# Encoder prologue: which weight-split steps use the first-load wait and trigger the reload of the raw QK and FFN weights

A Trainium2 kernel in raw Bass, reviewed for correctness before it was run.

## The reference

~~~python
import numpy as np
import jax
import jax.numpy as jnp
def _softmax(x, axis=-1):
    return jax.nn.softmax(x, axis=axis)
def _gelu(x):
    return jax.nn.gelu(x, approximate=True)
def _silu(x):
    return jax.nn.silu(x)
def _sigmoid(x):
    return jax.nn.sigmoid(x)
def _layernorm(x, axis=-1, eps=1e-05):
    m = jnp.mean(x, axis=axis, keepdims=True)
    v = jnp.var(x, axis=axis, keepdims=True)
    return (x - m) / jnp.sqrt(v + eps)
def _scatter_add(tgt, idx, src, axis=0):
    return tgt.at[idx].add(src)
def _segment_sum(src, seg, n):
    return jax.ops.segment_sum(src, seg, n)
kernel_name = 'mk_early_fusion_embed_d1_tok_img768_r4_b86a06'
def setup_inputs(seed: int=0):
    np.random.seed(seed)
    _w = jnp.asarray
    def _rec_inputs():
        import jax
        import jax.numpy as jnp
        _rk = jax.random.key(seed)
        x = -0.00016672 + 0.999947 * jax.random.normal(jax.random.fold_in(_rk, 1), (8, 3, 112, 112), jnp.float32)
        x_txt = jax.random.randint(jax.random.fold_in(_rk, 51), (8, 512), 0, 31983, jnp.int32)
        return (x, x_txt)
    x, x_txt = _rec_inputs()
    def _L0_tok_setup():
        import jax, jax.numpy as jnp
        import numpy as np
        P = 16
        EPS = 1e-05
        def _patchify(x):
            B, C, H, W = x.shape
            x = x.reshape(B, C, H // P, P, W // P, P)
            x = x.transpose(0, 2, 4, 1, 3, 5)
            return x.reshape(B, H // P * (W // P), C * P * P)
        key = jax.random.key(seed)
        k1, k2, k3 = jax.random.split(key, 3)
        dim = 192
        patch_dim = 3 * P * P
        x = jax.random.normal(k1, (64, 3, 96, 96), dtype=jnp.float32)
        W_proj = jax.random.normal(k2, (dim, patch_dim), dtype=jnp.float32) * (1.0 / np.sqrt(patch_dim))
        b_proj = jax.random.normal(k3, (dim,), dtype=jnp.float32) * 0.01
        gamma = jnp.ones((dim,), dtype=jnp.float32)
        beta = jnp.zeros((dim,), dtype=jnp.float32)
        return {'x': x, 'W_proj': W_proj, 'b_proj': b_proj, 'gamma': gamma, 'beta': beta}
    _L0_tok_all = _L0_tok_setup()
    _L0_tok_in = {k: v for k, v in _L0_tok_all.items() if k in ('W_proj', 'b_proj', 'gamma', 'beta')}
    del _L0_tok_all
    def _L0_txt_setup():
        import jax, jax.numpy as jnp
        import numpy as np
        NUM_HEADS = 12
        LN_EPS = 1e-05
        def _pe(seq_len, d_model):
            pos = np.arange(seq_len, dtype=np.float32)[:, None]
            div = np.exp(np.arange(0, d_model, 2, dtype=np.float32) * (-np.log(10000.0) / d_model))
            pe = np.zeros((seq_len, d_model), dtype=np.float32)
            pe[:, 0::2] = np.sin(pos * div)
            pe[:, 1::2] = np.cos(pos * div)
            return jnp.asarray(pe)
        def _ln(x, g, b):
            m = jnp.mean(x, axis=-1, keepdims=True)
            v = jnp.mean(jnp.square(x - m), axis=-1, keepdims=True)
            return (x - m) * jax.lax.rsqrt(v + LN_EPS) * g + b
        key = jax.random.key(seed)
        B, S, V, D, L, F = (8, 128, 8000, 192, 4, 768)
        ks = jax.random.split(key, 8)
        sc = 0.02
        return {'x_ids': jax.random.randint(ks[0], (B, S), 0, V), 'emb': jax.random.normal(ks[1], (V, D), jnp.float32) * sc, 'Wq': jax.random.normal(ks[2], (L, D, D), jnp.float32) * sc, 'bq': jnp.zeros((L, D), jnp.float32), 'Wk': jax.random.normal(ks[3], (L, D, D), jnp.float32) * sc, 'bk': jnp.zeros((L, D), jnp.float32), 'Wv': jax.random.normal(ks[4], (L, D, D), jnp.float32) * sc, 'bv': jnp.zeros((L, D), jnp.float32), 'Wo': jax.random.normal(ks[5], (L, D, D), jnp.float32) * sc, 'bo': jnp.zeros((L, D), jnp.float32), 'g1': jnp.ones((L, D), jnp.float32), 'bn1': jnp.zeros((L, D), jnp.float32), 'W1': jax.random.normal(ks[6], (L, D, F), jnp.float32) * sc, 'bw1': jnp.zeros((L, F), jnp.float32), 'W2': jax.random.normal(ks[7], (L, F, D), jnp.float32) * sc, 'bw2': jnp.zeros((L, D), jnp.float32), 'g2': jnp.ones((L, D), jnp.float32), 'bn2': jnp.zeros((L, D), jnp.float32)}
    _L0_txt_all = _L0_txt_setup()
    _L0_txt_in = {k: v for k, v in _L0_txt_all.items() if k in ('emb', 'Wq', 'bq', 'Wk', 'bk', 'Wv', 'bv', 'Wo', 'bo', 'g1', 'bn1', 'W1', 'bw1', 'W2', 'bw2', 'g2', 'bn2')}
    del _L0_txt_all
    def _L0_attn_setup():
        import jax, jax.numpy as jnp
        import numpy as np
        B, N, D, H, DH = (64, 197, 192, 12, 64)
        MASK_VAL = -987654321.0
        key = jax.random.key(seed)
        k1, k2, k3 = jax.random.split(key, 3)
        x = jax.random.normal(k1, (B, N, D), dtype=jnp.float32)
        W_qkv = jax.random.normal(k2, (3 * H * DH, D), dtype=jnp.float32) * 0.02
        scale = jnp.full((H,), DH ** (-0.5), dtype=jnp.float32)
        W_out = jax.random.normal(k3, (D, H * DH), dtype=jnp.float32) * 0.02
        b_out = jnp.zeros((D,), dtype=jnp.float32)
        return {'x': x, 'W_qkv': W_qkv, 'scale': scale, 'W_out': W_out, 'b_out': b_out}
    _L0_attn_all = _L0_attn_setup()
    _L0_attn_in = {k: v for k, v in _L0_attn_all.items() if k in ('W_qkv', 'scale', 'W_out', 'b_out')}
    del _L0_attn_all
    def _L0_ffn_setup():
        import jax, jax.numpy as jnp
        import numpy as np
        NUM_EXPERTS = 8
        TOP_K = 2
        INIT_STD = 0.02
        key = jax.random.key(seed)
        k = jax.random.split(key, 6)
        B, S, D, F, E = (2, 512, 192, 768, NUM_EXPERTS)
        hidden_states = jax.random.normal(k[0], (B, S, D), dtype=jnp.float32)
        gate_w = jax.random.normal(k[1], (D, E), dtype=jnp.float32) * (1.0 / np.sqrt(D))
        w_up = jax.random.normal(k[2], (E, D, F), dtype=jnp.float32) * INIT_STD
        b_up = jnp.zeros((E, F), dtype=jnp.float32)
        w_down = jax.random.normal(k[3], (E, F, D), dtype=jnp.float32) * INIT_STD
        b_down = jnp.zeros((E, D), dtype=jnp.float32)
        return {'hidden_states': hidden_states, 'gate_w': gate_w, 'w_up': w_up, 'b_up': b_up, 'w_down': w_down, 'b_down': b_down}
    _L0_ffn_all = _L0_ffn_setup()
    _L0_ffn_in = {k: v for k, v in _L0_ffn_all.items() if k in ('gate_w', 'w_up', 'b_up', 'w_down', 'b_down')}
    del _L0_ffn_all
    return {'x': x, 'x_txt': x_txt, 'L0_tok_W_proj': _L0_tok_in['W_proj'], 'L0_tok_b_proj': _L0_tok_in['b_proj'], 'L0_tok_gamma': _L0_tok_in['gamma'], 'L0_tok_beta': _L0_tok_in['beta'], 'L0_txt_emb': _L0_txt_in['emb'], 'L0_txt_Wq': _L0_txt_in['Wq'], 'L0_txt_bq': _L0_txt_in['bq'], 'L0_txt_Wk': _L0_txt_in['Wk'], 'L0_txt_bk': _L0_txt_in['bk'], 'L0_txt_Wv': _L0_txt_in['Wv'], 'L0_txt_bv': _L0_txt_in['bv'], 'L0_txt_Wo': _L0_txt_in['Wo'], 'L0_txt_bo': _L0_txt_in['bo'], 'L0_txt_g1': _L0_txt_in['g1'], 'L0_txt_bn1': _L0_txt_in['bn1'], 'L0_txt_W1': _L0_txt_in['W1'], 'L0_txt_bw1': _L0_txt_in['bw1'], 'L0_txt_W2': _L0_txt_in['W2'], 'L0_txt_bw2': _L0_txt_in['bw2'], 'L0_txt_g2': _L0_txt_in['g2'], 'L0_txt_bn2': _L0_txt_in['bn2'], 'L0_attn_W_qkv': _L0_attn_in['W_qkv'], 'L0_attn_scale': _L0_attn_in['scale'], 'L0_attn_W_out': _L0_attn_in['W_out'], 'L0_attn_b_out': _L0_attn_in['b_out'], 'L0_ffn_gate_w': _L0_ffn_in['gate_w'], 'L0_ffn_w_up': _L0_ffn_in['w_up'], 'L0_ffn_b_up': _L0_ffn_in['b_up'], 'L0_ffn_w_down': _L0_ffn_in['w_down'], 'L0_ffn_b_down': _L0_ffn_in['b_down']}
def reference(x, x_txt, L0_tok_W_proj, L0_tok_b_proj, L0_tok_gamma, L0_tok_beta, L0_txt_emb, L0_txt_Wq, L0_txt_bq, L0_txt_Wk, L0_txt_bk, L0_txt_Wv, L0_txt_bv, L0_txt_Wo, L0_txt_bo, L0_txt_g1, L0_txt_bn1, L0_txt_W1, L0_txt_bw1, L0_txt_W2, L0_txt_bw2, L0_txt_g2, L0_txt_bn2, L0_attn_W_qkv, L0_attn_scale, L0_attn_W_out, L0_attn_b_out, L0_ffn_gate_w, L0_ffn_w_up, L0_ffn_b_up, L0_ffn_w_down, L0_ffn_b_down):
    import jax
    import jax.numpy as jnp
    def _L0_tok_ref(x, W_proj, b_proj, gamma, beta):
        import jax, jax.numpy as jnp
        import numpy as np
        P = 16
        EPS = 1e-05
        def _patchify(x):
            B, C, H, W = x.shape
            x = x.reshape(B, C, H // P, P, W // P, P)
            x = x.transpose(0, 2, 4, 1, 3, 5)
            return x.reshape(B, H // P * (W // P), C * P * P)
        patches = _patchify(x)
        y = jnp.einsum('bnp,dp->bnd', patches, W_proj) + b_proj
        mean = jnp.mean(y, axis=-1, keepdims=True)
        var = jnp.var(y, axis=-1, keepdims=True)
        y = (y - mean) * jax.lax.rsqrt(var + EPS)
        return y * gamma + beta
    def _L0_txt_ref(x_ids, emb, Wq, bq, Wk, bk, Wv, bv, Wo, bo, g1, bn1, W1, bw1, W2, bw2, g2, bn2):
        import jax, jax.numpy as jnp
        import numpy as np
        NUM_HEADS = 12
        LN_EPS = 1e-05
        def _pe(seq_len, d_model):
            pos = np.arange(seq_len, dtype=np.float32)[:, None]
            div = np.exp(np.arange(0, d_model, 2, dtype=np.float32) * (-np.log(10000.0) / d_model))
            pe = np.zeros((seq_len, d_model), dtype=np.float32)
            pe[:, 0::2] = np.sin(pos * div)
            pe[:, 1::2] = np.cos(pos * div)
            return jnp.asarray(pe)
        def _ln(x, g, b):
            m = jnp.mean(x, axis=-1, keepdims=True)
            v = jnp.mean(jnp.square(x - m), axis=-1, keepdims=True)
            return (x - m) * jax.lax.rsqrt(v + LN_EPS) * g + b
        B, S = x_ids.shape
        D = emb.shape[1]
        H = NUM_HEADS
        dk = D // H
        h = emb[x_ids] + _pe(S, D)
        def layer(h, p):
            wq, bq_, wk, bk_, wv, bv_, wo, bo_, g1_, bn1_, w1, b1_, w2, b2_, g2_, bn2_ = p
            def heads(y):
                return y.reshape(B, S, H, dk).transpose(0, 2, 1, 3)
            q = heads(h @ wq + bq_)
            k = heads(h @ wk + bk_)
            v = heads(h @ wv + bv_)
            scores = jnp.einsum('bhqd,bhkd->bhqk', q, k) / jnp.sqrt(jnp.float32(dk))
            attn = jax.nn.softmax(scores, axis=-1)
            o = jnp.einsum('bhqk,bhkd->bhqd', attn, v)
            o = o.transpose(0, 2, 1, 3).reshape(B, S, D)
            h = _ln(h + o @ wo + bo_, g1_, bn1_)
            ff = jax.nn.relu(h @ w1 + b1_) @ w2 + b2_
            h = _ln(h + ff, g2_, bn2_)
            return (h, None)
        h, _ = jax.lax.scan(layer, h, (Wq, bq, Wk, bk, Wv, bv, Wo, bo, g1, bn1, W1, bw1, W2, bw2, g2, bn2))
        return h
    def _L0_attn_ref(x, W_qkv, scale, W_out, b_out):
        import jax, jax.numpy as jnp
        import numpy as np
        B, N, D, H, DH = (64, 197, 192, 12, 64)
        MASK_VAL = -987654321.0
        b, n, _ = x.shape
        h, d = (H, DH)
        qkv = x @ W_qkv.T
        q, k, v = jnp.split(qkv, 3, axis=-1)
        def split_heads(t):
            return t.reshape(b, n, h, d).transpose(0, 2, 1, 3)
        q, k, v = (split_heads(q), split_heads(k), split_heads(v))
        dots = jnp.einsum('bhid,bhjd->bhij', q, k) * scale[None, :, None, None]
        diag = jnp.eye(n, dtype=bool)
        dots = jnp.where(diag[None, None], MASK_VAL, dots)
        attn = jax.nn.softmax(dots, axis=-1)
        out = jnp.einsum('bhij,bhjd->bhid', attn, v)
        out = out.transpose(0, 2, 1, 3).reshape(b, n, h * d)
        return out @ W_out.T + b_out
    def _L0_ffn_ref(hidden_states, gate_w, w_up, b_up, w_down, b_down):
        import jax, jax.numpy as jnp
        import numpy as np
        NUM_EXPERTS = 8
        TOP_K = 2
        INIT_STD = 0.02
        B, S, D = hidden_states.shape
        E = gate_w.shape[1]
        x = hidden_states.reshape(-1, D)
        T = x.shape[0]
        logits = x @ gate_w
        probs = jax.nn.softmax(logits, axis=-1)
        top_w, top_i = jax.lax.top_k(probs, TOP_K)
        combine = jnp.zeros((T, E), dtype=x.dtype).at[jnp.arange(T)[:, None], top_i].add(top_w)
        h = jax.nn.gelu(jnp.einsum('td,edf->tef', x, w_up) + b_up, approximate=False)
        y = jnp.einsum('tef,efd->ted', h, w_down) + b_down[None, :, :]
        out = jnp.einsum('ted,te->td', y, combine)
        return out.reshape(B, S, D)
    h = _L0_tok_ref(x, L0_tok_W_proj, L0_tok_b_proj, L0_tok_gamma, L0_tok_beta)
    h = jnp.concatenate([h, _L0_txt_ref(x_txt, L0_txt_emb, L0_txt_Wq, L0_txt_bq, L0_txt_Wk, L0_txt_bk, L0_txt_Wv, L0_txt_bv, L0_txt_Wo, L0_txt_bo, L0_txt_g1, L0_txt_bn1, L0_txt_W1, L0_txt_bw1, L0_txt_W2, L0_txt_bw2, L0_txt_g2, L0_txt_bn2)], axis=1)
    h = h + _L0_attn_ref(_layernorm(h, axis=-1), L0_attn_W_qkv, L0_attn_scale, L0_attn_W_out, L0_attn_b_out)
    h = h + _L0_ffn_ref(_layernorm(h, axis=-1), L0_ffn_gate_w, L0_ffn_w_up, L0_ffn_b_up, L0_ffn_w_down, L0_ffn_b_down)
    return h
_drawn_inputs = setup_inputs
def setup_inputs(seed=0):
    import zlib
    import numpy as np
    out = dict(_drawn_inputs(seed))
    spreads = {'L0_tok_gamma': (1.0, 0.2),
     'L0_tok_beta': (0.0, 0.355),
     'L0_txt_bq': (0.0, 0.8),
     'L0_txt_bk': (0.0, 0.8),
     'L0_txt_bv': (0.0, 0.1),
     'L0_txt_bo': (0.0, 0.1),
     'L0_txt_g1': (1.0, 0.2),
     'L0_txt_bn1': (0.0, 0.1),
     'L0_txt_bw1': (0.0, 0.1),
     'L0_txt_bw2': (0.0, 0.1),
     'L0_txt_g2': (1.0, 0.2),
     'L0_txt_bn2': (0.0, 0.1),
     'L0_attn_scale': (0.125, 0.6),
     'L0_attn_b_out': (0.0, 0.1),
     'L0_ffn_b_up': (0.0, 0.632),
     'L0_ffn_b_down': (0.0, 0.1)}
    factors = {'L0_tok_b_proj': 8.0, 'L0_txt_Wq': 8.0, 'L0_txt_Wk': 8.0}
    for name, (base, spread) in spreads.items():
        noise = np.random.default_rng([zlib.crc32(name.encode()), seed]).standard_normal(out[name].shape)
        drawn = base * np.exp(spread * noise) if base else spread * noise
        out[name] = jnp.asarray(drawn.astype(out[name].dtype))
    for name, factor in factors.items():
        out[name] = (out[name] * factor).astype(out[name].dtype)
    return out
~~~

## The kernel before

This version failed with a data race:

~~~text
RaceCondition: Single-core race (core 0)
READ(wqk) without proper synchronization with prior op WRITE(wqk) that updates wqk_in to 80, but this READ only waited on wqk_in >= 64. The prior op is SDMA packets on HWDGE queue of SP (qSPDynamicHW) engines 0,1,2,3,4,5,6,7,8,9,10,11,12,13,14,15 (#28 on engine 0).
Prior Instruction I-5870 :  SP DMACopy wait:S[pool]>=18 out=[dt.float32@wqk_set:[[768, 96], [1, 384]]] in=[dt.float32@in_wqk_set:[[768, 96], [1, 384]]] queue=qSPDynamicHW mode=Copy oob_is_err=True cce_op=AluOpType.bypass single_packet=False ant_dge_precooked=True  update:S[wqk_in]+=16
Current Instruction I-5352 :  PL TensorCopy out=[dt.float32r@wqk_hi_set:[[768, 128], [1, 768]]] in=[dt.float32@wqk_set:[[768, 128], [1, 768]]]  update:S[pool]++1
~~~

Parts that the change does not touch are left out, as marked.

~~~python
import numpy as np
import concourse.bass as bass
from concourse import mybir
from contextlib import ExitStack
F32 = mybir.dt.float32
F32R = mybir.dt.float32r
BF16 = mybir.dt.bfloat16
I32 = mybir.dt.int32
U32 = mybir.dt.uint32
ALU = mybir.AluOpType
ACT = mybir.ActivationFunctionType
AX = mybir.AxisListType.X
B, IMG, TXT, D = 8, 49, 512, 192
N = IMG + TXT
P = 128
KC = 96
EPS = 1e-5
LAYERS, H1, DK = 4, 12, 16
FF = 768
H2, DH = 12, 64
EXPERTS = 8
VOCAB = 8000
BIG = 987654321.0
BASE = 16
# ... lines 25 to 29 left out
RING = 3
def spread(main, side):
    out, done = [], 0
    for i, step in enumerate(main):
        out.append(step)
        due = len(side) * (i + 1) // len(main)
        out, done = out + side[done:due], due
    return out
class Counts:
# ... lines 39 to 44 left out
    def total(self, name):
        return len(self.tables[name])
    def end(self):
        return {name: self.start[name] + self.total(name) for name in self.tables}
# ... lines 49 to 61 left out
class Region:
    def __init__(self, stage, past, steps, base, turn0, free, looped=False):
        self.stage, self.names, added = stage, stage.names, stage.added
        self.steps, self.turn0, self.looped, self.base, self.skip = steps, turn0, looped, base, len(past)
        every = self.every = past + steps
        self.where, self.sums = {}, {n: [0] for n in self.names}
# ... lines 68 to 103 left out
ORDER = "jeehemehememhmepemhemheepheejeppmemememmfepmmfefmjmpjemmfmffefmepemfemfmmpmfmfjjfp"
JOBS = ("tx", "qk", "v", "max", "maxt", "exp", "nt", "ot", "wo", "ft", "f1", "f2")
ON_ACT = ("tx", "qk", "maxt", "exp", "ev", "ot", "ft", "f1")
ON_DVE = ("qk", "v", "max", "nt", "wo", "ft", "f2")
PARTS = {"v": 2, "wo": 2, "f1": 2, "f2": 4}
GROUP = 2
def half_steps(s, without=""):
# ... lines 111 to 120 left out
    for k in ORDER:
# ... lines 122 to 124 left out
        if step == ("qk", 1, 2) and not set("jw") & set(without):
            out.append(("split", "wqk"))
        if step == ("f1", 1, 2, 1) and not set("fw") & set(without):
            out.append(("split", "w1"))
        if step[0] == "ln" and step[2] == 2 and "r" not in without:
            out.append(("res", o))
# ... lines 131 to 137 left out
AHEAD = ([("split", "wqk", 0)] + stream(0, "j")[:1] + [("image", 0)] + stream(0, "j")[1:] + stream(1, "jw")[:1] + [("image", 1)]
         + stream(1, "jw")[1:4] + [("image", 2)] + stream(1, "jw")[4:] + [("split", "w1", 0), ("res", 0)]
         + [("words", b) for b in range(2, B)] + stream(1, "m"))
FIRST = half_steps(0, "hf") + half_steps(1)
BODY = half_steps(0) + half_steps(1)
FINAL = half_steps(0, "j") + half_steps(1, "mjr")
CLOSE = stream(0, "hf")
def added(name, step):
    kind = step[0]
    if name == "pool":
        if kind == "split":
            return 2
        return {"tx": 3, "wo": 2, "f2": 2, "res": 1, "ln": 3 if kind == "ln" and step[2] == 1 else 2}.get(kind, 0) * last_part(step)
# ... lines 151 to 160 left out
def encoder_phase(nc, dram, tokens):
    TURNS = LAYERS * B // 2
    start = {n: BASE for n in Encoder.names}
    R_AHEAD = Region(Encoder, [], AHEAD, start, -1, range(RING))
    R_FIRST = Region(Encoder, AHEAD, FIRST, R_AHEAD.end(), 0, range(RING))
    R_SECOND = Region(Encoder, AHEAD + FIRST, BODY, R_FIRST.end(), 1, range(RING))
    R_LOOP = Region(Encoder, BODY, BODY, R_SECOND.end(), 2, R_SECOND.free_at_start, looped=True)
    assert R_LOOP.free_at_start == R_LOOP.free_at_end == R_SECOND.free_at_start
    LOOPS = TURNS - 3
    after_loop = {n: R_LOOP.base[n] + LOOPS * R_LOOP.total(n) for n in Encoder.names}
    R_FINAL = Region(Encoder, BODY, FINAL, after_loop, TURNS - 1, R_LOOP.free_at_start)
    R_CLOSE = Region(Encoder, BODY + FINAL, CLOSE, R_FINAL.end(), TURNS, R_LOOP.free_at_start)
    with ExitStack() as ctx:
        sb = lambda n, s, d=F32: ctx.enter_context(nc.sbuf_tensor(n, s, d))
        sem = lambda n: ctx.enter_context(nc.semaphore(n))
# ... lines 176 to 215 left out
        ring = [ctx.enter_context(nc.psum_tensor(f"ring{i}", [P, 2, 512], F32)) for i in range(RING)]
        acc = [ctx.enter_context(nc.psum_tensor(f"acc{i}", [P, 512], F32)) for i in range(2)]
        qk_dram = [nc.dram_tensor(f"qk_scratch{s}", [2, 2 * D, TXT], F32, kind="Internal").ap() for s in range(2)]
# ... lines 219 to 235 left out
        CHUNKS = ((P, slice(0, P)), (D - P, slice(P, D)))
        IT, IR = B * IMG // 98, 98
# ... lines 238 to 254 left out
        def _(pe):
# ... lines 256 to 263 left out
            def steps(R, it):
                for now, step in enumerate(R.steps):
                    kind, s = step[0], step[1]
                    if step == ("image", 0):
                        pe.wait_ge(patches_in, 48)
                        for i in range(IT):
# ... lines 270 to 272 left out
                            last.then_inc(tok_mm, 1)
                    if kind in ("ev", "ln", "res", "split", "image", "words"):
                        continue
                    if kind != "pv":
# ... lines 277 to 363 left out
                    elif kind == "f1":
                        m, j = step[2:]
                        if m == 0 and j == 0:
                            pe.wait_ge(b1_in, per_turn(R, it, 16, 16 - 16 * s))
                            await_step(pe, R, it, "dve", ("ft", s), now)
                            await_step(pe, R, it, "pool", ("split", "both" if R is R_FIRST else "w1"), now)
                        f = P * (2 * m + j)
                        last = product(buf[:, j, :], w1, slice(f, f + P), h1T_hi, h1T_lo)
# ... lines 372 to 498 left out
                    if kind not in ON_DVE or not last_part(step):
                        continue
                    buf = ring[R.buffer[now]]
                    if kind == "qk":
                        m = step[2]
                        v.wait_ge(act, R.done(it, "act", step, now + 1))
                        nc.vector.scalar_tensor_tensor(qk_lo[:, m, :], buf[:, 0, :], bqk[:, m:m + 1],
                                                       qk_hi[:, m, :].bitcast(F32), ALU.add, ALU.subtract).then_inc(dve, 1)
                        continue
                    if kind == "ft":
                        v.wait_ge(act, R.done(it, "act", step, now + 1))
                        nc.vector.tensor_tensor(h1T_lo[:, :], buf[:, 0, :], h1T_hi[:, 0, :].bitcast(F32), ALU.subtract)
                        nc.vector.tensor_tensor(h1T_hi[D - P:P, 1, :], buf[0:D - P, 1, :], h1T_hi[0:D - P, 1, :].bitcast(F32),
                                                ALU.subtract).then_inc(dve, 1)
                        continue
                    v.wait_ge(mm, R.done(it, "mm", step, now + 1))
                    if kind == "nt":
                        a = step[2]
                        if R is R_FIRST and a == 0:
                            v.wait_ge(tok_stored, 16 * (B - 4))
                        heads = buf[:, :, 0:H1 * 32].rearrange("p a (h d) -> p a h d", d=32)
                        link(nc.vector.reciprocal(inv[:, 2 * a:2 * a + 2, :], heads[:, :, :, DK]))
                        nc.vector.tensor_tensor(o[:, 2 * a:2 * a + 2, :].rearrange("p a (h d) -> p a h d", d=DK),
                                                heads[:, :, :, 0:DK],
                                                inv[:, 2 * a:2 * a + 2, :].rearrange("p a (h d) -> p a h d", d=1).to_broadcast([P, 2, H1, DK]),
                                                ALU.mult).then_inc(dve, 1)
                    elif kind == "v":
                        nc.vector.tensor_tensor(
                            vals[s][:, :, :, 0:DK].rearrange("p (a b) h d -> p a (b h) d", a=2),
                            buf[:, :, 0:2 * D].rearrange("p a (h d) -> p a h d", d=DK),
                            bv[:, :].rearrange("p (a h d) -> p a h d", a=1, d=DK).to_broadcast([P, 2, 2 * H1, DK]),
                            ALU.add).then_inc(dve, 1)
                    elif kind == "max":
                        t, i = step[2:]
                        nc.vector.tensor_reduce(mx[s][:, i, :].rearrange("p (r t) -> p r t", r=2)[:, :, t], buf[:, :, :],
                                                AX, ALU.max).then_inc(dve, 1)
                    elif kind in ("wo", "f2"):
                        await_step(v, R, it, "pool", ("res", s) if kind == "wo" else ("ln", s, 1), now)
                        r = res[s]
                        v.wait_ge(ln, ln_value())
                        link_y = nc.vector.tensor_tensor(y[:, :, :].rearrange("p (a b) d -> p a (b d)", a=2), buf[:, :, 0:2 * D],
                                                         r[:, :, :].rearrange("p (a b) d -> p a (b d)", a=2), ALU.add)
                        link_y.then_inc(dve, 1)
                        v.wait_ge(dve, R.done(it, "dve", step, now + 1))
                        moments()
                assert at[0] == R.sums["ln"][-1]
            def add_places(b):
                v.wait_ge(gathered[b], 64)
                v.wait_ge(pos_in, 16)
                nc.vector.tensor_tensor(res[b][:, :, :], words[b], pos[:, :, :], ALU.add)
                nc.vector.tensor_tensor(h_in[b][:, :, :], words[b], pos[:, :, :], ALU.add).then_inc(tok_sum, 1)
                v.wait_ge(tok_sum, b + 1)
                v.sem_inc(res_in[b], 16)
                v.sem_inc(h_loaded[b], 16)
            v.wait_ge(ids_in, 16)
            nc.vector.tensor_copy(idf, ids).then_inc(tok_dve, 1)
            v.wait_ge(tok_dve, 1)
            nc.vector.tensor_scalar(neg, idf, 0.0, float(VOCAB), ALU.is_lt, ALU.mult).then_inc(tok_dve, 1)
            v.wait_ge(tok_dve, 2)
            nc.vector.tensor_tensor(idf, idf, neg, ALU.add).then_inc(tok_dve, 1)
            v.wait_ge(tok_dve, 3)
            nc.vector.tensor_scalar(idu, idf, 0.0, float(VOCAB - 1), ALU.max, ALU.min).then_inc(tok_dve, 1)
            for buf in ring:
                last = nc.vector.memset(buf[:, :, :], 0.0)
            last.then_inc(ones_set, 1)
            for s in range(2):
                nc.vector.memset(k_st[s][:, :, :].bitcast(F32), 1.0)
                if s == 0:
                    add_places(0)
                nc.vector.memset(q_st[s][:, :, :].bitcast(F32), 0.0)
                nc.vector.memset(vals[s][:, :, :, :], 1.0).then_inc(ones_set, 1)
                if s == 0:
                    add_places(1)
            v.sem_inc(mm, BASE)
            v.sem_inc(dve, BASE)
            v.sem_inc(ln, BASE)
            v.wait_ge(wx_in, 80)
            v.wait_ge(ones_set, 3)
            for R in (R_AHEAD, R_FIRST, R_SECOND):
                steps(R, 0)
            with v.Fori(0, LOOPS) as it:
                steps(R_LOOP, it)
            for R in (R_FINAL, R_CLOSE):
                steps(R, 0)
        @block.gpsimd
        def _(g):
            def lane(name):
                return {"bo": 0, "g1": 1, "bn1": 2, "bw2": 3, "g2": 4, "bn2": 5}[name]
            wide = lambda name: rows[:, lane(name):lane(name) + 1, :].to_broadcast([P, 4, D])
            def steps(R, it):
                for now, step in enumerate(R.steps):
                    kind, s = step[0], step[1]
                    if kind == "split":
                        at = R.done(it, "pool", step, now + 1) - added("pool", step)
                        if R is R_AHEAD:
                            g.wait_ge(raw_in[s], 64)
                        else:
                            g.wait_ge(raw_in[s], per_turn(R, it, 64, 192 if s == "wqk" else 64))
                            await_step(g, R, it, "mm", ("qk", 1, 2) if s == "wqk" else ("f1", 1, 2, 1), now)
                        hi, lo = wqk if s == "wqk" else w1
                        g.sem_inc(tick, 1)
                        nc.gpsimd.tensor_copy(hi[:, :, :], raw[s][:, :, :]).then_inc(pool, 1)
                        g.wait_ge(pool, at + 1)
                        nc.gpsimd.tensor_tensor(lo[:, :, :], raw[s][:, :, :], hi[:, :, :].bitcast(F32), ALU.subtract).then_inc(pool, 1)
                    elif step == ("image", 1):
                        g.wait_ge(tok_dve, 4 + 3 * IT)
                        rsqrt_steps(nc, g, tick, rstd[0:IR, :], mv[0:IR, :, 1], var_eps[0:IR, :], half[0:IR, :], tok_pool, 1)
                    elif kind == "words":
                        if s == 2:
                            gather(2)
                        if s + 1 < B:
                            gather(s + 1)
                        g.wait_ge(gathered[s], 64)
                        g.wait_ge(pos_in, 16)
                        nc.gpsimd.tensor_tensor(words[s], words[s], pos[:, :, :], ALU.add).then_inc(tok_pool, 1)
                    elif kind == "tx":
                        at = R.done(it, "pool", step, now + 1) - 3
                        await_step(g, R, it, "act", step, now + 1)
                        g.sem_inc(tick, 1)
                        nc.gpsimd.tensor_copy(hT_hi[:, :, :], hT[:, :, :]).then_inc(pool, 1)
                        g.wait_ge(pool, at + 1)
                        nc.gpsimd.tensor_tensor(hT_lo[:, :], hT[:, 0, :], hT_hi[:, 0, :].bitcast(F32), ALU.subtract).then_inc(pool, 1)
                        g.wait_ge(pool, at + 2)
                        nc.gpsimd.tensor_tensor(hT_hi[D - P:P, 1, :], hT[0:D - P, 1, :], hT_hi[0:D - P, 1, :].bitcast(F32),
                                                ALU.subtract).then_inc(pool, 1)
                        g.wait_ge(pool, at + 3)
                        g.sem_inc(tick, 1)
                    elif kind == "res":
                        g.wait_ge(res_in[s], 16 if R is R_AHEAD else per_turn(R, it, 16, 32 - 16 * s))
                        g.wait_ge(bo_in, 16 if R is R_AHEAD else per_turn(R, it, 16, 32 - 16 * s))
                        nc.gpsimd.tensor_tensor(res[s][:, :, :], res[s][:, :, :], wide("bo"), ALU.add).then_inc(pool, 1)
                    elif kind in ("wo", "f2") and last_part(step):
                        g.wait_ge(ln, R.done(it, "ln", step, now + 1))
                        rsqrt_steps(nc, g, tick, rstd[:, :], mv[:, :, 1], var_eps[:, :], half[:, :], pool,
                                    R.done(it, "pool", step, now + 1) - 1)
                    elif kind == "ln":
                        which = step[2]
                        out = h1 if which == 1 else h_out
                        g.wait_ge(norm1_in if which == 1 else norm2_in, per_turn(R, it, 16, 16 - 16 * s))
                        if which == 2:
                            g.wait_ge(stored[1 - s], per_turn(R, it, 16, 16))
                        g.wait_ge(ln, R.done(it, "ln", step, now + 1))
                        at = R.done(it, "pool", step, now + 1) - (3 if which == 1 else 2)
                        nc.gpsimd.tensor_tensor(out[:, :, :], yn[:, :, :], wide("g1" if which == 1 else "g2"),
                                                ALU.mult).then_inc(pool, 1)
                        g.wait_ge(pool, at + 1)
                        nc.gpsimd.tensor_tensor(out[:, :, :], out[:, :, :], wide("bn1" if which == 1 else "bn2"),
                                                ALU.add).then_inc(pool, 1)
                        if which == 1:
                            g.wait_ge(pool, at + 2)
                            nc.gpsimd.tensor_tensor(res[s][:, :, :], out[:, :, :], wide("bw2"), ALU.add).then_inc(pool, 1)
            def gather(b):
                for i in range(4):
                    g.indirect_dma_start(words[b][:, i, :], None, dram["emb"],
                                         bass.IndirectOffsetOnAxis(ap=idu[:, 4 * b + i:4 * b + i + 1], axis=0)).then_inc(gathered[b], 16)
            nc.gpsimd.memset(half[:, :], -0.5)
            g.sem_inc(pool, BASE)
            g.wait_ge(tok_dve, 4)
            for b in range(2):
                gather(b)
            for R in (R_AHEAD, R_FIRST, R_SECOND):
                steps(R, 0)
            with g.Fori(0, LOOPS) as it:
                steps(R_LOOP, it)
            for R in (R_FINAL, R_CLOSE):
                steps(R, 0)
        @block.sync
        def _(sp):
            def rows_192(dst, src, done):
                parts = [(0, 0, KC, 0, 0), (KC, 0, P - KC, 1, 0), (0, 1, D - P, 1, P - KC)]
                if done is not wx_in:
                    parts.append((D - P, 1, D - P, 1, P - KC))
                for p0, c, rows, chunk, first in parts:
                    sp.dma_start(dst[p0:p0 + rows, c, :], src[first:first + rows, chunk, :]).then_inc(done, 16)
            def load_project_weights(layer):
                rows_192(wv, dram["wv"][layer], wx_in)
                sp.dma_start(bqk[:, :], dram["bqk"][layer]).then_inc(wx_in, 16)
                sp.dma_start(bv[:, :], dram["bv2"][layer].partition_broadcast(P)).then_inc(wx_in, 16)
            def load_raw(name, layer):
                rows_192(raw[name], dram[name][layer], raw_in[name])
            def load_wo(layer):
                for c, row, g, hh, heads in ((0, 0, 0, 0, 4), (0, 64, 1, 0, 2), (1, 0, 1, 2, 2), (1, 32, 2, 0, 4)):
                    src = dram["wo"][layer].rearrange("(h x) g n -> g h x n", x=32)[g, hh:hh + heads, 0:DK, :]
                    sp.dma_start(wo[row:row + DK * heads, c, :], src).then_inc(wo_in, 16)
            def load_b1(layer):
                sp.dma_start(b1[:, :], dram["b1"][layer]).then_inc(b1_in, 16)
            def load_w2(layer):
                sp.dma_start(w2[:, :, :], dram["w2"][layer]).then_inc(w2_in, 16)
            def load_rows(layer, first, last, loaded):
                sp.dma_start(rows[:, first:last, :], dram["enc_rows"][layer][first:last, :].partition_broadcast(P)).then_inc(loaded, 16)
            def spill(R, it, s, now):
                await_step(sp, R, it, "act", ("qk", s, 2), now)
                if R is not R_AHEAD:
                    for g in range(3):
                        sp.sem_inc(tick, 1)
                        sp.wait_ge(stacked[s][g], per_turn(R, it, 192, 192))
                sp.sem_inc(tick, 1)
                await_step(sp, R, it, "dve", ("qk", s, 2), now)
                for part, t in ((0, qk_hi), (1, qk_lo)):
                    sp.dma_start(qk_dram[s][part].rearrange("(m p) n -> p m n", p=P),
                                 t[:, :, :].bitcast(F32)).then_inc(spilled[s], 16)
            def stack(R, it, s, g, now):
                sp.wait_ge(spilled[s], 32 if R is R_AHEAD else per_turn(R, it, 32, 64))
                sp.sem_inc(tick, 1)
                await_step(sp, R, it, "mm", ("exp", s, 2 * g + 1, 3), now)
                pairs = slice(GROUP * g, GROUP * g + GROUP)
                for r in range(2):
                    for st, first, parts in ((q_st, 0, (0, 1, 0)), (k_st, D, (0, 0, 1))):
                        for c, part in enumerate(parts):
                            src = qk_dram[s][part][first:first + D, :].rearrange("(t r d) n -> r d t n", r=2, d=DK)
                            p0 = 64 * r + DK * c
                            sp.dma_start(st[s][p0:p0 + DK, pairs, :].bitcast(F32), src[r][:, pairs, :]).then_inc(stacked[s][g], 16)
            def store(R, it, s, batch, now):
                await_step(sp, R, it, "pool", ("ln", s, 2), now)
                sp.sem_inc(tick, 1)
                sp.dma_start(h_dram[batch], h_out[:, :, :]).then_inc(stored[s], 16)
            def steps(R, it):
                turn = it + R.turn0
                order = {step: now + 1 for now, step in enumerate(R.steps)}
                stack_at = {(s, g): max(order[("exp", s, 2 * g + 1, 3)], order[("qk", s, 2)])
                            for s in range(2) for g in range(3)} if R in (R_FIRST, R_SECOND, R_LOOP) else {}
                for now, step in enumerate(R.steps, 1):
                    s = step[1]
                    if step in (("exp", 0, 0, 1), ("exp", 1, 0, 1)):
                        if R is not R_FIRST:
                            store(R, it, s, (turn + 3) % 4 * 2 + s, now)
                        if s == 0 and R is not R_FINAL:
                            await_step(sp, R, it, "dve", ("v", 1, 1), now)
                            sp.sem_inc(tick, 1)
                            load_project_weights((turn + 1) // 4)
                            await_step(sp, R, it, "pool", ("split", "wqk"), now)
                            sp.sem_inc(tick, 1)
                            load_raw("wqk", (turn + 2) // 4 % LAYERS)
                        if s == 1 and R is not R_FIRST:
                            await_step(sp, R, it, "pool", ("ln", 1, 2), now)
                            sp.sem_inc(tick, 1)
                            load_rows(turn // 4, 4, 6, norm2_in)
                    if step[0] == "split" and R is R_AHEAD:
                        await_step(sp, R, it, "pool", step, now)
                        load_raw(s, 0)
                    if step == ("image", 2):
                        sp.wait_ge(tok_dve, 6 + 4 * IT)
                        for b in range(B):
                            p0 = IMG * (b % 2)
                            sp.dma_start(tokens[b * N:b * N + IMG, :], tok_z[p0:p0 + IMG, b // 2, :]).then_inc(image_stored, 16)
                    if step[0] == "words":
                        sp.wait_ge(tok_pool, 2 + s - 1)
                        sp.dma_start(h_dram[s], words[s]).then_inc(word_stored[s % 2] if s < 4 else tok_stored, 16)
                        if s < 4:
                            sp.wait_ge(word_stored[s % 2], 16)
                            sp.dma_start(h_in[s % 2][:, :, :], h_dram[s]).then_inc(h_loaded[s % 2], 16)
                    if step == ("tx", s) and R is not R_AHEAD:
                        await_step(sp, R, it, "mm", step, now)
                        sp.sem_inc(tick, 1)
                        if R is R_LOOP:
                            sp.wait_ge(stored[s], per_turn(R, it, 16, 0))
                            sp.sem_inc(tick, 1)
                        sp.dma_start(h_in[s][:, :, :], h_dram[(turn + 2) % 4 * 2 + s]).then_inc(h_loaded[s], 16)
                    if step == ("f2", s, 3) and R is not R_CLOSE and not (R is R_FINAL and s == 0):
                        await_step(sp, R, it, "dve", step, now)
                        sp.sem_inc(tick, 1)
                        sp.dma_start(res[s][:, :, :], h_dram[(turn + 1 - s) % 4 * 2 + s]).then_inc(res_in[s], 16)
                    if step == ("ln", 1, 1) and R is not R_CLOSE:
                        await_step(sp, R, it, "mm", ("wo", 1, 1), now)
                        sp.sem_inc(tick, 1)
                        load_wo(turn // 4)
                    if step == ("f1", 1, 2, 1) and R is not R_CLOSE:
                        await_step(sp, R, it, "act", step, now)
                        sp.sem_inc(tick, 1)
                        load_b1(turn // 4)
                        await_step(sp, R, it, "pool", ("ln", 1, 1), now)
                        sp.sem_inc(tick, 1)
                        load_rows(turn // 4, 1, 4, norm1_in)
                    if step == ("f2", 1, 3) and R is not R_CLOSE:
                        await_step(sp, R, it, "mm", step, now)
                        sp.sem_inc(tick, 1)
                        load_w2(turn // 4)
                        if R is not R_FINAL:
                            await_step(sp, R, it, "pool", ("split", "w1"), now)
                            sp.sem_inc(tick, 1)
                            load_raw("w1", (turn + 1) // 4)
                    if step == ("exp", 1, 0, 3) and R is not R_FINAL:
                        await_step(sp, R, it, "pool", ("res", 1), now)
                        sp.sem_inc(tick, 1)
                        load_rows((turn + 1) // 4, 0, 1, bo_in)
                    if step == ("qk", s, 2):
                        spill(R, it, s, now)
                        if R is R_AHEAD:
                            sp.wait_ge(ones_set, 2 + s)
                            for g in range(3):
                                stack(R, it, s, g, now)
                    for (s, g), at in stack_at.items():
                        if at == now:
                            stack(R, it, s, g, now)
            for s in range(2):
                sp.sem_inc(stored[s], 16)
            sp.dma_start(ids, dram["ids"]).then_inc(ids_in, 16)
            sp.dma_start(pos[:, :, :], dram["pos"]).then_inc(pos_in, 16)
            sp.dma_start(ident[:, :], dram["ident"]).then_inc(fixed_in, 16)
            load_raw("wqk", 0)
            sp.dma_start(patches, dram["patches"]).then_inc(patches_in, 16)
            sp.dma_start(wproj, dram["wproj"]).then_inc(patches_in, 16)
            sp.dma_start(tok_rows, dram["tok_rows"].partition_broadcast(P)).then_inc(patches_in, 16)
            load_project_weights(0)
            load_raw("w1", 0)
            load_rows(0, 0, 1, bo_in)
            load_wo(0)
            load_b1(0)
            load_w2(0)
            load_rows(0, 1, 4, norm1_in)
            load_rows(0, 4, 6, norm2_in)
            for R in (R_AHEAD, R_FIRST, R_SECOND):
                steps(R, 0)
            with sp.Fori(0, LOOPS) as it:
                steps(R_LOOP, it)
            steps(R_FINAL, 0)
            store(R_CLOSE, 0, 0, 6, 0)
            store(R_CLOSE, 0, 1, 7, len(CLOSE))
            for s in range(2):
                sp.wait_ge(stored[s], 16 * TURNS + 16)
                sp.wait_ge(h_loaded[s], 16 * (TURNS + 1))
                sp.wait_ge(res_in[s], 16 * TURNS)
                for g in range(3):
                    sp.wait_ge(stacked[s][g], 192 * TURNS)
                sp.wait_ge(max_in[s], 32 * TURNS)
                sp.wait_ge(spilled[s], 32 * TURNS)
TILES = [(i, min(P, N - P * i)) for i in range((N + P - 1) // P)]
NE = N + N % 2
COLS = ((0, 2 * P), (2 * P, N - 2 * P))
COLS_E = ((0, 2 * P), (2 * P, NE - 2 * P))
GH = 4
GROUPS = H2 // GH
PAIRS = H2 // 2
A_ORDER = "qqvweevewemsqvmvsmmsmssqevmwswmesweeeemmsmpsmsmsmsspemmsspeemseqmpmspespmsmsqeelsppeqpxemesmspqpemseeelemsmqpmsempsmssmpsqmesmpseeememsspemsmepseemmpssqmemssmsqseppeqxqepmmssmspeeemsmspeeepepemmsmspsmsmmsmseesmsmmspmssempseeemeppsemsmseesepeppexppp"
# ... lines 833 to 851 left out
A_AHEAD = ([("ln", 0), ("ln", 1), ("t", 0), ("t", 1)] + [("qk", c, h) for h in (0, 2) for c in "qk"]
           + [x for h in range(GH) for i, _ in TILES for x in (("max", h, i), ("sum", h, i))] + [("lse", 0), ("maxt", 0)])
A_FIRST = batch_steps(["w"])
A_BODY = batch_steps([])
A_FINAL = batch_steps(["next"])
A_CLOSE = [("wo", i) for i, _ in TILES]
# ... lines 858 to 880 left out
def attention_phase(nc, dram, tokens, fused):
    start = {n: BASE for n in Attention.names}
    R_AHEAD = Region(Attention, [], A_AHEAD, start, -1, range(RING))
    R_FIRST = Region(Attention, A_AHEAD, A_FIRST, R_AHEAD.end(), 0, range(RING))
    R_SECOND = Region(Attention, A_AHEAD + A_FIRST, A_BODY, R_FIRST.end(), 1, range(RING))
    R_LOOP = Region(Attention, A_BODY, A_BODY, R_SECOND.end(), 2, R_SECOND.free_at_start, looped=True)
    assert R_LOOP.free_at_start == R_LOOP.free_at_end == R_SECOND.free_at_start
    LOOPS = B - 3
    after_loop = {n: R_LOOP.base[n] + LOOPS * R_LOOP.total(n) for n in Attention.names}
    R_FINAL = Region(Attention, A_BODY, A_FINAL, after_loop, B - 1, R_LOOP.free_at_start)
    R_CLOSE = Region(Attention, A_BODY + A_FINAL, A_CLOSE, R_FINAL.end(), B, R_LOOP.free_at_start)
    with ExitStack() as ctx:
        sb = lambda n, s, d=F32: ctx.enter_context(nc.sbuf_tensor(n, s, d))
        sem = lambda n: ctx.enter_context(nc.semaphore("a_" + n))
# ... lines 895 to 922 left out
        ring = [ctx.enter_context(nc.psum_tensor(f"a_ring{i}", [P, 2, 512], F32)) for i in range(RING)]
        acc = ctx.enter_context(nc.psum_tensor("a_acc", [P, 2, 512], F32))
# ... lines 925 to 1266 left out
T_ALL = (B * N + P - 1) // P
R_LAST = B * N - P * (T_ALL - 1)
GT = 12
BLOCK = 2 * P
NBLOCKS = (2 * B * N + EXPERTS * (BLOCK - 1)) // BLOCK
PLACES = 4
NBLOCKS += -NBLOCKS % PLACES
MOST = (B * N + BLOCK - 1) // BLOCK
def route_phase(nc, dram, fused, normed, logits_dram, slots_in):
    turns = T_ALL // GT
    assert turns * GT == T_ALL
    with ExitStack() as ctx:
        sb = lambda n, s, d=F32: ctx.enter_context(nc.sbuf_tensor(n, s, d))
        sem = lambda n: ctx.enter_context(nc.semaphore("r_" + n))
# ... lines 1281 to 1292 left out
        ps_t = ctx.enter_context(nc.psum_tensor("r_ps_t", [P, 2, GT * P], F32))
        ps_g = ctx.enter_context(nc.psum_tensor("r_ps_g", [P, 512], F32))
# ... lines 1295 to 1366 left out
def place_phase(nc, dram, logits_dram, normed, slots_in, expert_rows, weight, slot):
    E, T = EXPERTS, T_ALL
    with ExitStack() as ctx:
        sb = lambda n, s, d=F32: ctx.enter_context(nc.sbuf_tensor(n, s, d))
        sem = lambda n: ctx.enter_context(nc.semaphore("p_" + n))
# ... lines 1372 to 1402 left out
        ps = [ctx.enter_context(nc.psum_tensor(f"p_ps{k}", [P, 512], F32)) for k in range(2)]
# ... lines 1404 to 1518 left out
BUFFERS = 6
# ... lines 1520 to 1530 left out
M_AHEAD = [("hi", 0, 0), ("hi", 0, 1), ("lo", 0, 0), ("hi", 0, 2), ("lo", 0, 1), ("t", 0)]
M_FIRST = blocks_turn(["last"])
M_BODY = blocks_turn()
M_FINAL = blocks_turn(["next"])
M_CLOSE = [("down", PLACES - 1, 0), ("down", PLACES - 1, 1)]
# ... lines 1536 to 1546 left out
def blocks_phase(nc, dram, slots_in, slots_out, expert_rows):
# ... lines 1548 to 1550 left out
    R_AHEAD = Region(Blocks, [], M_AHEAD, start, -1, range(BUFFERS))
    R_FIRST = Region(Blocks, M_AHEAD, M_FIRST, R_AHEAD.end(), 0, range(BUFFERS))
    R_SECOND = Region(Blocks, M_AHEAD + M_FIRST, M_BODY, R_FIRST.end(), 1, range(BUFFERS))
    R_LOOP = Region(Blocks, M_BODY, M_BODY, R_SECOND.end(), 2, R_SECOND.free_at_start, looped=True)
    assert R_LOOP.free_at_start == R_LOOP.free_at_end == R_SECOND.free_at_start
    LOOPS = turns - 3
    after_loop = {n: R_LOOP.base[n] + LOOPS * R_LOOP.total(n) for n in Blocks.names}
    R_FINAL = Region(Blocks, M_BODY, M_FINAL, after_loop, turns - 1, R_LOOP.free_at_start)
    R_CLOSE = Region(Blocks, M_BODY + M_FINAL, M_CLOSE, R_FINAL.end(), turns, R_LOOP.free_at_start)
    with ExitStack() as ctx:
        sb = lambda n, s, d=F32: ctx.enter_context(nc.sbuf_tensor(n, s, d))
        each = lambda n, s, d=F32: [sb(f"m_{n}{b}", s, d) for b in range(PLACES)]
        sem = lambda n: ctx.enter_context(nc.semaphore("m_" + n))
        LOW = D - P
# ... lines 1565 to 1577 left out
        ring = [ctx.enter_context(nc.psum_tensor(f"m_ring{i}", [P, 512], F32)) for i in range(BUFFERS)]
# ... lines 1579 to 1731 left out
def combine_phase(nc, fused, slots_out, weight, slot, out_dram):
    T, CH = T_ALL, 6
    chunks = T // CH
    with ExitStack() as ctx:
        sb = lambda n, s, d=F32: ctx.enter_context(nc.sbuf_tensor(n, s, d))
        sem = lambda n: ctx.enter_context(nc.semaphore("c_" + n))
# ... lines 1738 to 1780 left out
def experts_phase(nc, dram, fused, out_dram):
    internal = lambda n, s, d=F32: nc.dram_tensor(n, s, d, kind="Internal").ap()
# ... lines 1783 to 1787 left out
    with ExitStack() as ctx:
        weight = ctx.enter_context(nc.sbuf_tensor("weight", [P, 2, T_ALL], F32))
        slot = ctx.enter_context(nc.sbuf_tensor("slot", [P, 2, T_ALL], U32))
# ... lines 1791 to 1794 left out
def build(nc, dram, out):
    tokens = nc.dram_tensor("tokens", [(B + 1) * N, D], F32, kind="Internal").ap()
    fused = nc.dram_tensor("fused", [P * T_ALL, D], F32, kind="Internal").ap()
# ... lines 1798 to 1800 left out
def kernel(**inputs):
# ... lines 1802 to 1851 left out
    for name, value in laid.items():
        arrays[f"in_{name}"] = con(value)
        dram[name] = nc.dram_tensor(f"in_{name}", value.shape, mybir.dt.from_np(value.dtype), kind="ExternalInput").ap()
    out = nc.dram_tensor("out", (B, N, D), F32, kind="ExternalOutput").ap()
# ... lines 1856 to 1859 left out
~~~

## The change

The encoder keeps raw fp32 copies of the QK and first FFN weights in SBUF. GpSimd splits them into float32r high and low parts, and the sync engine reloads the raw buffer for a later turn. The prologue `AHEAD` holds opening splits, written with three fields, and an ordinary two-field `("split", "wqk")` that arrives through `stream(1, "jw")`. The change selects the opening behaviour (wait for 64, reload layer 0) by the form of the step instead of by the region. The ordinary split in `AHEAD` then follows the same counted waits as in every later turn.

~~~diff
--- before.py
+++ after.py
@@ -589,9 +589,9 @@
                 for now, step in enumerate(R.steps):
                     kind, s = step[0], step[1]
                     if kind == "split":
                         at = R.done(it, "pool", step, now + 1) - added("pool", step)
-                        if R is R_AHEAD:
+                        if len(step) == 3:
                             g.wait_ge(raw_in[s], 64)
                         else:
                             g.wait_ge(raw_in[s], per_turn(R, it, 64, 192 if s == "wqk" else 64))
                             await_step(g, R, it, "mm", ("qk", 1, 2) if s == "wqk" else ("f1", 1, 2, 1), now)
@@ -732,9 +732,9 @@
                         if s == 1 and R is not R_FIRST:
                             await_step(sp, R, it, "pool", ("ln", 1, 2), now)
                             sp.sem_inc(tick, 1)
                             load_rows(turn // 4, 4, 6, norm2_in)
-                    if step[0] == "split" and R is R_AHEAD:
+                    if step[0] == "split" and len(step) == 3:
                         await_step(sp, R, it, "pool", step, now)
                         load_raw(s, 0)
                     if step == ("image", 2):
                         sp.wait_ge(tok_dve, 6 + 4 * IT)
~~~

## The check

The check is the build for the chip, then a run in the instruction-level simulator with its race detector on. The run must end, and the outputs must be finite and agree with the reference within bounds. The ways it can end:

A. it passes
B. a data race: two accesses to the same memory (SBUF, PSUM or DRAM) that nothing orders, a PSUM bank conflict among them
C. a semaphore race: a wait that different increments can meet, or an increment or clear that is not ordered with a wait and can change what the wait sees
D. deadlock or hang: instructions wait on each other for ever, whether the build finds the cycle, the simulator stops, or the run times out
E. NaN or inf turns up in an output or on the way
F. wrong values: finite, but they differ from the reference by more than the check allows
G. a read of memory that was never written or still holds another tile's data, or an access out of bounds
H. the build refuses the kernel: no space, an operand or instruction that the hardware rules do not allow, or a check of the builder such as low-precision accumulation
I. the chip stops the program with an error

## The review, before the run

**What failed before.** The prior DMA waited for `S[pool]>=18`, which is `BASE` plus the two increments of the opening split. It is therefore the second `load_raw("wqk", 0)`. The reader was the next `wqk` split in `AHEAD`, which also took the `R is R_AHEAD` branch and waited for only 64.

**Which steps are affected.** `ORDER` holds six `j`: tx, three qk and two v. With the split after `("qk", 1, 2)`, `stream(1, "jw")` reads tx, qk0, qk1, qk2, split, v0, v1. The slice `[4:]` thus starts with the two-field split. Both explicit splits in `AHEAD` have three fields, so `len(step) == 3` picks exactly those.

**raw_in["wqk"], load against wait.**
- The initial load brings it to 64, and the opening split waits for 64.
- The sync engine awaits that split and reloads, giving 128.
- The ordinary `AHEAD` split waits for `per_turn(R, it, 64, 192)`. With `turn0 = -1` this is 128, if the hidden helper is linear in the turn. All four DMAs of the second load are then required. The Trainium skill's DMA page says only the full count proves that data has landed.
- The sync engine no longer reloads at that step. `R_FIRST` loads at `("exp", 0, 0, 1)`, giving 192, and its split waits for 192.
- Turn 14 is the last to load: 17 loads make 1088, and its split waits for 64·14 + 192 = 1088. The old extra reload would have left every later wait one load short, so both halves of the change are needed.

**raw_in["w1"].** The initial load and the `AHEAD` reload give 128. `FIRST` has no `("f1", 1, 2, 1)`, so the next split is in `R_SECOND`: 64 + 64 = 128. `FINAL` waits for 1024 after 16 loads. This is consistent.

**WAR on wqk_hi and wqk_lo.** The old branch skipped the wait on the matmuls. The split now runs `await_step(g, R, it, "mm", ("qk", 1, 2), now)`, and qk(1,2) stands earlier in the list. PE cannot still be reading the weights.

**WAR on the raw buffer.** In `FIRST` the sync engine awaits `("split", "wqk")`, which resolves to the `AHEAD` step, before it loads. The opening reload awaits its own split.

**Deadlock.** GpSimd now waits for qk(1,2), which needs earlier GpSimd work (tx of half 1) and ring buffers freed by ScalarE and VectorE. It also waits for a load that the sync engine issued at the first step of `AHEAD`. No cycle appears.

**PE readers.** In `R_FIRST`, f1 awaits `("split", "both")`, a step that none of the visible lists contains. Missing steps must be tolerated, since `stack` awaits `exp` in `AHEAD` too and the build already succeeded. Order still holds: the transposes of `h1` need the later GpSimd `ln` count, which lies past the w1 split on the same semaphore. The same reasoning through tx covers qk against the wqk splits.

**Layers.** A wqk split in turn t serves projections for turn t+2. The load uses `(turn + 2) // 4`, and layer 0 is right for turn −1. w1 uses `(turn + 1) // 4`, loaded one turn ahead. Both are right.

**tok_pool.** `image` 1 gives 2 and `words` s raises it to s+1, which matches `2 + s - 1`.

**Shapes and numerics.** Neither changes. The split writes the same values as before.

**Least trusted place.** The earlier run stopped in the middle of `AHEAD`, so later parts of this revision are unproved. In `FIRST`, tx(s) loads `h_dram[4 + s]`, which the `words` stores wrote under `tok_stored`. The sync block never waits on `tok_stored`; only VectorE is seen to, at `nt`. The Trainium skill's DMA page says that sharing a queue does not order such a pair. A wait in the omitted PE lines could order it. The change does not touch this path, which looks older than the split work.

A 0.75, B 0.14, C 0.02, D 0.02, E 0.01, F 0.03, G 0.01, H 0.01, I 0.01

Forecast: A.

## The result

The version failed with a data race.

~~~text
RaceCondition: Single-core race (core 0)
READ(tokens) without proper synchronization with prior op WRITE(tokens) that updates tok_stored to 16, but this READ only waited on tok_stored >= 0. Both are SDMA packets (numbered per (queue, engine) ring, over the whole run, in the order their producers registered them): prior is packets on HWDGE queue of SP (qSPDynamicHW) engines 0,1,2,3,4,5,6,7,8,9,10,11,12,13,14,15 (#124 on engine 0); current is packets on HWDGE queue of SP (qSPDynamicHW) engines 0,1,2,3,4,5,6,7,8,9,10,11,12,13,14,15 (#128 on engine 0): same ring (engine 0), but no packet from #124 up to (not including) #128 carries DMB,  [cut]
Prior Instruction I-5994 :  SP DMACopy wait:S[tok_pool]>=5 out=[dt.float32@tokens_set+440256:[[192, 128], [24576, 4], [1, 192]]] in=[dt.float32@relu_set+1536:[[3072, 128], [192, 4], [1, 192]]] queue=qSPDynamicHW mode=Copy oob_is_err=True cce_op=AluOpType.bypass single_packet=False ant_dge_precooked=True  update:S[tok_stored]+=16
Current Instruction I-6003 :  SP DMACopy out=[dt.float32@h_in0_set:[[768, 128], [192, 4], [1, 192]]] in=[dt.float32@tokens_set+440256:[[192, 128], [24576, 4], [1, 192]]] queue=qSPDynamicHW mode=Copy oob_is_err=True cce_op=AluOpType.bypass single_packet=False ant_dge_precooked=True  update:S[h_loaded0]+=16
~~~

## The repair

A later version passed the same check. Against the failing version:

~~~diff
--- before.py
+++ after.py
@@ -744,18 +744,20 @@
                     if step[0] == "words":
                         sp.wait_ge(tok_pool, 2 + s - 1)
                         sp.dma_start(h_dram[s], words[s]).then_inc(word_stored[s % 2] if s < 4 else tok_stored, 16)
                         if s < 4:
                             sp.wait_ge(word_stored[s % 2], 16)
                             sp.dma_start(h_in[s % 2][:, :, :], h_dram[s]).then_inc(h_loaded[s % 2], 16)
                     if step == ("tx", s) and R is not R_AHEAD:
                         await_step(sp, R, it, "mm", step, now)
                         sp.sem_inc(tick, 1)
+                        if R is R_FIRST and s == 0:
+                            sp.wait_ge(tok_stored, 16 * (B - 4))
                         if R is R_LOOP:
                             sp.wait_ge(stored[s], per_turn(R, it, 16, 0))
                             sp.sem_inc(tick, 1)
                         sp.dma_start(h_in[s][:, :, :], h_dram[(turn + 2) % 4 * 2 + s]).then_inc(h_loaded[s], 16)
                     if step == ("f2", s, 3) and R is not R_CLOSE and not (R is R_FINAL and s == 0):
                         await_step(sp, R, it, "dve", step, now)
                         sp.sem_inc(tick, 1)
                         sp.dma_start(res[s][:, :, :], h_dram[(turn + 1 - s) % 4 * 2 + s]).then_inc(res_in[s], 16)
                     if step == ("ln", 1, 1) and R is not R_CLOSE:
~~~

## Why

**The fault.** Two DMAs on the sync engine touch the same DRAM rows, and nothing makes the second wait for the first.

The writer is in the `words` steps of `AHEAD`: `sp.dma_start(h_dram[s], words[s]).then_inc(word_stored[s % 2] if s < 4 else tok_stored, 16)`. For s = 4 to 7 it posts on `tok_stored`, and the sync block does not wait there.

The reader is the `("tx", s)` branch: `sp.dma_start(h_in[s][:, :, :], h_dram[(turn + 2) % 4 * 2 + s]).then_inc(h_loaded[s], 16)`.

**Matching the message.**
- The prior instruction has `wait:S[tok_pool]>=5`. The code waits for `2 + s - 1`, so s = 4. It is the first increment of `tok_stored`, to 16, as the message says.
- The current instruction writes `h_in0_set`, so s = 0. In `R_FIRST` the turn is 0, and (0 + 2) % 4 · 2 + 0 = 4.
- Both carry offset 440256. One batch of `tokens` is 561 · 192 = 107712 elements. Four batches plus 49 image rows give 430848 + 9408 = 440256, the first text row of batch 4.

Before the load the branch runs only `await_step(sp, R, it, "mm", step, now)` and a tick. The wait on `stored[s]` is for `R_LOOP` alone. VectorE's `v.wait_ge(tok_stored, 16 * (B - 4))` stands at `nt`, and the sync engine's load does not depend on it. Hence "only waited on tok_stored >= 0". The tool also rejects the shared ring as an order: no packet between #124 and #128 carries a barrier.

**What the change had to do with it.** Nothing directly. The edited conditions in the split code do not touch `tokens`. The earlier run stopped on `wqk` in `AHEAD`. With that race gone, the run reached the `tx` load of `FIRST`. The repair leaves the edited split conditions as they are and the result passes, so the check finds no fault in them.

**The repair.** The added lines are `if R is R_FIRST and s == 0:` and `sp.wait_ge(tok_stored, 16 * (B - 4))`. The count is 64, which needs all four stores complete.
- A wait for 16 would not be enough, because the four stores share one semaphore and early parts of later stores could fill the count. Of 16, 32, 48 and 64, only 64 proves that a given one of them is whole.
- The wait cannot block for ever: the same engine issued all four stores earlier, in `AHEAD`.
- The sync engine runs in order, so the one wait also covers what it issues afterwards. That includes the `tx` loads of `R_SECOND`, which read batches 6 and 7. It covers the s = 1 load of `R_FIRST`, batch 5, if that comes after the s = 0 load, as the condition relies on.

This is a cure: it makes the engine that issues the read wait for the completion of the write. The other lines of the hunk are context. The loads for s < 4 were already guarded by `sp.wait_ge(word_stored[s % 2], 16)`, and each of those semaphores gets only one store.

**Not settled.** The failing run stopped at the first race, so it does not show whether the load of batch 5 would also have been flagged. Nor does it show whether the data read was actually stale.

## On a chip

It can do harm: the Trainium skill's DMA page states that a DMA reading what an earlier one wrote may see stale bytes even on the same engine and queue. `h_in[0]` could then feed old DRAM contents into layer 0 for batch 4, giving wrong values with no error. How often the timing would allow it is not shown; the PE wait and the three other stores leave some gap, but guarantee nothing.

## The review in hindsight

The review named the cause and chose another letter. Its "Least trusted place" says that `tx(s)` loads `h_dram[4 + s]` in `FIRST`, that the `words` stores post on `tok_stored`, that "The sync block never waits on `tok_stored`", and that a shared queue does not order the pair. That is the fault the tool reported, yet B got 0.14.

The step that went wrong is "A wait in the omitted PE lines could order it. The change does not touch this path, which looks older than the split work." The first sentence filled a missing guard with a hoped-for one. The second counted age in favour of the path, although the paragraph had just said that the earlier run stopped in the middle of `AHEAD`. No run shown had got past that place.

The printed code leaned the other way. Two neighbouring reads of `h_dram` into `h_in` in the sync block have their own wait on the store: `word_stored[s % 2]` for s < 4, and `stored[s]` in `R_LOOP`. The `R_FIRST` load has neither, while the author-supplied count `16 * (B - 4)` appears, in the printed lines, only on VectorE at `nt`. That gap on the issuing engine deserved more weight than an unseen wait elsewhere.

The checks of the edited lines held: `raw_in` at 128 and 192, the added matmul wait, and no deadlock. The later version keeps those lines and passes.

## What to carry to other kernels

When a change removes the race that stopped a run, review everything after that point as code that has never run, however old it is. For each DMA that reads DRAM, find the wait on the writing DMA's completion semaphore, on the engine that issues the read or passed on to that engine by a later increment or a barrier; a shared queue does not order them. Where several stores in flight together share one semaphore, wait for the sum of all their increments. When the same buffer is read in several regions, compare the guards: a region that has none where its neighbours do is the first suspect.
